# A change to a kernel

A Trainium2 kernel in raw Bass. Each change is traced through the code before it is run; then its result is given, and at the end why.

## The inputs

From the reference program:

~~~python
kernel_name = 'mk_vit_tower_d1_tok_img768_r4_f95233'
~~~

The reference program's inputs, by name, type and shape:

~~~text
x: float32 [64, 3, 96, 96]
L0_tok_proj_w: float32 [192, 768]
L0_tok_proj_b: float32 [192]
L0_tok_cls_token: float32 [1, 1, 192]
L0_tok_pos_embedding: float32 [1, 37, 192]
L0_attn_W_lin: float32 [576, 192]
L0_attn_b_lin: float32 [576]
L0_attn_conv_w: float32 [576, 1, 3]
L0_attn_conv_b: float32 [576]
L0_attn_W_out: float32 [192, 192]
L0_attn_b_out: float32 [192]
L0_attn_h_param: float32 [2, 192, 512]
L0_attn_win_b: float32 [1, 192, 1]
L0_attn_alphas: float32 [1, 192, 1]
L0_attn_Bmat: float32 [2, 1, 192, 1]
L0_ffn_weights_in: float32 [21, 192]
L0_ffn_weights_out: float32 [21, 192]
~~~

## The kernel

This version passes the check below.

~~~python
from contextlib import ExitStack
import numpy as np
import concourse.bass as bass
from concourse import mybir
F32 = mybir.dt.float32
ALU = mybir.AluOpType
ACT = mybir.ActivationFunctionType
AX_X = mybir.AxisListType.X
IMAGES = 64
CHANNELS_IN, SIDE, PATCH = 3, 96, 16
PATCHES = (SIDE // PATCH) ** 2
SEQ = PATCHES + 1
POS = 40
TILE_IMAGES = 3
ROWS = TILE_IMAGES * POS
TILES = -(-IMAGES // TILE_IMAGES)
SLOTS = TILES * TILE_IMAGES
D = 192
KDIM = CHANNELS_IN * PATCH * PATCH
KCH = KDIM // 128
GROUPS = 3
DG = D // GROUPS
ORDERS = 2
ZC = (ORDERS + 1) * D
ZCH = [(c, min(128, ZC - c)) for c in range(0, ZC, 128)]
EPS = 1e-5
MAXLEN = 512
NODES = 21
TREE = 31
BATCH = 4
USLOTS = 3 * BATCH
STEPS = [list(range(t, min(t + BATCH, TILES))) for t in range(0, TILES, BATCH)]
SPARE_STEPS = [3, 5]
PITCH = 2 * POS
STRIP = (DG - 1) * PITCH + POS
BLK = 8
NBLK = DG // BLK
LATE = 3
HALVES = [sum(STEPS[:LATE], []), sum(STEPS[LATE:], [])]
def build(nc, xT, wproj, posb, wlinA, wlinB, convw, woutA, woutB, filt, fpar, lags, ident, wffi, wffo, out):
    ctx = ExitStack()
    with ctx:
        def sb(name, shape):
            return ctx.enter_context(nc.sbuf_tensor(name, shape, F32))
        def sem(name):
            return ctx.enter_context(nc.semaphore(name))
        bank = [ctx.enter_context(nc.psum_tensor(f"bank{i}", [128, 512], F32)) for i in range(8)]
        ident_sb = sb("ident_sb", [128, 128])
        wproj_sb = sb("wproj_sb", [128, KCH, D])
        pos_sb = sb("pos_sb", [ROWS, D])
        wlinA_sb = sb("wlinA_sb", [128, ZC])
        wlinB_sb = sb("wlinB_sb", [128, ZC])
        convw_sb = sb("convw_sb", [128, len(ZCH), 4])
        woutA_sb = sb("woutA_sb", [128, D])
        woutB_sb = sb("woutB_sb", [128, D])
        wffi_sb = sb("wffi_sb", [128, 2, NODES])
        wffo_sb = sb("wffo_sb", [128, D])
        neghalf = sb("neghalf", [ROWS, BATCH])
        xbuf = sb("xbuf", [128, BATCH, KCH * ROWS])
        h = sb("h", [ROWS, TILES, D])
        u = sb("u", [ROWS, USLOTS, D])
        stats = sb("stats", [ROWS, 2, 6])
        mv = sb("mv", [ROWS, TILES, 2])
        vareps = sb("vareps", [ROWS, BATCH])
        rstd = sb("rstd", [ROWS, TILES])
        uTA = sb("uTA", [128, 2, BATCH * ROWS])
        uTB = sb("uTB", [128, 2, BATCH * ROWS])
        zc = sb("zc", [128, 2, len(ZCH), BATCH * ROWS])
        nmax = sb("nmax", [ROWS, TILES, ORDERS])
        esum = sb("esum", [ROWS, TILES, ORDERS])
        rsum = sb("rsum", [ROWS, TILES, ORDERS])
        stage = sb("stage", [ROWS, BATCH, GROUPS, ORDERS + 1, DG])
        posb_sb = stage[:, 0].rearrange("p g a d -> p (g a d)")[:, 0:2 * D].rearrange("p (a d) -> p a d", a=2)
        X3 = sb("X3", [ROWS, SLOTS, ORDERS + 1, DG])
        filt_sb = sb("filt_sb", [128, 2, ORDERS, 2 * POS])
        fpar_sb = sb("fpar_sb", [128, 2, 4])
        lags_sb = sb("lags_sb", [128, POS])
        env = sb("env", [128, 2, POS])
        fabs = sb("fabs", [128, 2, ORDERS, POS])
        rnorm = sb("rnorm", [128, ORDERS, POS])
        ones_sb = sb("ones_sb", [128, 128])
        scratch = nc.dram_tensor("filter_rows", [ORDERS, D + 1, PITCH], F32, kind="Internal").ap()
        toep0_sb = sb("toep0_sb", [128, DG * ROWS])
        toep = [toep0_sb[0:ROWS, :].rearrange("p (a b) -> p a b", b=ROWS), sb("toep1_sb", [ROWS, DG, ROWS])]
        late_slots = SLOTS - -(-STRIP // ((ORDERS + 1) * DG))
        strip = [toep[1][:, :, :].rearrange("p a b -> p (a b)")[:, 0:STRIP],
                 X3[:, late_slots:, :, :].rearrange("p b a d -> p (b a d)")[:, 0:STRIP]]
        xflat = xbuf[:, :, :].rearrange("p a b -> p (a b)")
        AHEAD = DG * ROWS // (KCH * ROWS)
        def images(t):
            if t < BATCH:
                return xbuf[:, t, :]
            if t < BATCH + AHEAD:
                return toep0_sb[:, (t - BATCH) * KCH * ROWS:(t - BATCH + 1) * KCH * ROWS]
            return xbuf[:, (t - AHEAD) % BATCH, :]
        def images_free(queue, t):
            if t >= BATCH + AHEAD:
                before = t - AHEAD - BATCH if t < AHEAD + 2 * BATCH else t - BATCH
                queue.wait_ge(tok_ready, before + 1)
        zflat = zc[:, 0].rearrange("p a b -> p (a b)")
        ytmp = [zflat[0:ROWS, k * 512:(k + 1) * 512].rearrange("p (b d) -> p b d", d=BLK) for k in range(2)]
        spare = xflat[0:ROWS, 4 * ROWS:4 * ROWS + BATCH * (ORDERS + 1) * D].rearrange(
            "p (t g a d) -> p t g a d", t=BATCH, g=GROUPS, a=ORDERS + 1)
        vTA = [xflat[:, k * ROWS:(k + 1) * ROWS] for k in range(2)]
        vTB = [xflat[:, (2 + k) * ROWS:(3 + k) * ROWS] for k in range(2)]
        n2TA, n2TB = uTA, uTB
        tflat = toep0_sb[0:ROWS, :]
        used = [0]
        def part(n):
            used[0] += n
            return tflat[:, used[0] - n:used[0]]
        act_ = [part(len(ts) * NODES).rearrange("p (t n) -> p t n", n=NODES) for ts in HALVES]
        sgn = [part(len(ts) * 15).rearrange("p (t n) -> p t n", n=15) for ts in HALVES]
        reach = [part(len(ts) * (TREE + 1)).rearrange("p (t n) -> p t n", n=TREE + 1) for ts in HALVES]
        coef = [part(len(ts) * (TREE + 1)).rearrange("p (t n) -> p t n", n=TREE + 1) for ts in HALVES]
        q = [part(len(ts) * 8).rearrange("p (t n) -> p t n", n=8) for ts in HALVES]
        last = [part(len(ts) * 6).rearrange("p (t n) -> p t n", n=6) for ts in HALVES]
        sums = [part(len(ts) * 2).rearrange("p (t n) -> p t n", n=2) for ts in HALVES]
        coefT = sb("coefT", [128, 2, BATCH * ROWS])
        warm = coefT[:, :, :].rearrange("p a b -> p (a b)")
        WARM_START, WARM_MOVE = 2, (3, 3, 4, 2)
        warm_ready = sem("warm_ready")
        w_first = [sem(f"w_first{k}") for k in range(2)]
        w_pos = sem("w_pos")
        w_rest = sem("w_rest")
        w_late = sem("w_late")
        w_filt = sem("w_filt")
        x_in = [sem(f"x_in{t}") for t in range(TILES)]
        const_ready = sem("const_ready")
        ones_ready = sem("ones_ready")
        pos_ready = sem("pos_ready")
        tok_ready = sem("tok_ready")
        h_ready = sem("h_ready")
        st_ready = sem("st_ready")
        mv_ready = sem("mv_ready")
        ve_ready = sem("ve_ready")
        rstd_ready = sem("rstd_ready")
        u_ready = sem("u_ready")
        uT_ready = sem("uT_ready")
        uT_copied = sem("uT_copied")
        z_ready = sem("z_ready")
        tap2_ready = sem("tap2_ready")
        tap1_ready = sem("tap1_ready")
        zc_ready = sem("zc_ready")
        xs_ready = sem("xs_ready")
        v_ready = sem("v_ready")
        max_ready = sem("max_ready")
        exp_ready = sem("exp_ready")
        rsum_ready = sem("rsum_ready")
        gate_ready = sem("gate_ready")
        gate_last = sem("gate_last")
        vtok_ready = sem("vtok_ready")
        moved = [sem(f"moved{k}") for k in range(4)]
        moved_pool = sem("moved_pool")
        moved_act = sem("moved_act")
        env_exp = sem("env_exp")
        filt_step = sem("filt_step")
        norm_all = sem("norm_all")
        filt_saved = sem("filt_saved")
        toep_made = sem("toep_made")
        toep_in = [sem(f"toep_in{i}") for i in range(ORDERS)]
        y_ready = sem("y_ready")
        gated = sem("gated")
        v_added = sem("v_added")
        wout_ready = sem("wout_ready")
        vT_ready = sem("vT_ready")
        vT_copied = sem("vT_copied")
        o_ready = sem("o_ready")
        h2_ready = sem("h2_ready")
        st2_ready = sem("st2_ready")
        mv2_ready = sem("mv2_ready")
        ve2_ready = sem("ve2_ready")
        rstd2_ready = sem("rstd2_ready")
        n2_ready = sem("n2_ready")
        n2T_ready = sem("n2T_ready")
        n2T_copied = sem("n2T_copied")
        logit_ready = sem("logit_ready")
        gelu_ready = sem("gelu_ready")
        tree = sem("tree")
        coef_ready = sem("coef_ready")
        cT_ready = sem("cT_ready")
        cT_copied = sem("cT_copied")
        ffn_ready = sem("ffn_ready")
        f_copied = sem("f_copied")
        out_early = sem("out_early")
        out_ready = sem("out_ready")
        stored = sem("stored")
        BACK = {1: [0], 2: [1], 3: [2, 3]}
        BLOCKS_AT = {(2 + n // 3, n % 3 * 2): [n] for n in range(ORDERS * GROUPS)}
        def back(g, c):
            return [STEPS[g][k] for k in BACK.get(c, []) if 0 <= g and k < len(STEPS[g])]
        def at(g, k):
            return STEPS[g][k:k + 1] if 0 <= g < len(STEPS) and k >= 0 else []
        def pairs_of(g):
            return list(range(STEPS[g][0] // 2, STEPS[g][-1] // 2 + 1))
        def turned_in(g, c):
            return pairs_of(g)[c - 2:c - 1] if g < len(STEPS) and c >= 2 else []
        def turned_behind(t):
            p = (t - BATCH - 3) // BATCH * 2 + (t - BATCH - 3) % BATCH
            return [p] if t >= BATCH + 3 and (t - BATCH - 3) % BATCH < 2 else []
        def logits_behind(t):
            return [t // BATCH - 2] if t >= 2 * BATCH and t % BATCH == 1 else []
        PAIRS = [[ts[k], ts[k + 1]] for ts in STEPS for k in range(0, len(ts), 2)]
        def staged(t):
            return (spare if t // BATCH in SPARE_STEPS else stage)[:, t % BATCH:]
        def slot_free(queue, t):
            step = t // BATCH
            if step == SPARE_STEPS[0]:
                queue.wait_ge(tok_ready, TILES)
            elif step:
                p = (t - BATCH * (2 if step > SPARE_STEPS[0] else 1)) // 2
                queue.wait_ge(moved[p % 4], 16 * len(PARTS) * (p // 4 + 1))
        def strips(queue, i):
            queue.wait_ge(filt_saved, 16 * 3)
            for g in range(GROUPS):
                src = bass.AP(scratch.tensor, (i * (D + 1) + g * DG + 1) * PITCH - (POS - SEQ), [[1, POS], [1, STRIP]])
                queue.dma_start(strip[i][g * POS:(g + 1) * POS, :], src).then_inc(toep_in[i], 16)
        EARLY = LATE * BATCH // 2
        f_sb = [toep[1][:, :, :].rearrange("p a b -> p (a b)")[:, k * 2 * D:(k + 1) * 2 * D] for k in range(EARLY)]
        def f_rows(p):
            return h[:, 2 * p:2 * p + 2].rearrange("p t d -> p (t d)")
        def added(queue, p):
            if p < EARLY:
                queue.wait_ge(out_early, p + 1)
            else:
                queue.wait_ge(out_ready, p - EARLY + 1)
        PARTS = [(j, g) for j in range(TILE_IMAGES) for g in range(GROUPS)]
        POOL_PARTS = {len(PAIRS) - 3: 3, len(PAIRS) - 2: 3, len(PAIRS) - 1: 3}
        ACT_PARTS = {len(PAIRS) - 2: 3, len(PAIRS) - 1: 3}
        SP_PARTS = {p: len(PARTS) - POOL_PARTS.get(p, 0) - ACT_PARTS.get(p, 0) for p in range(len(PAIRS))}
        DVE_SCALES = STEPS[-2][0]
        def move(queue, p, parts, signal):
            if 2 * p < DVE_SCALES:
                queue.wait_ge(gate_ready, 2 * p + 2)
            else:
                queue.wait_ge(gate_last, 2 * p + 2 - DVE_SCALES)
            queue.wait_ge(vtok_ready, 2 * p + 2)
            t0 = 2 * p
            if TILE_IMAGES * (t0 + 2) > late_slots:
                queue.wait_ge(toep_made, ORDERS * GROUPS)
            for j, g in parts:
                queue.dma_start(
                    X3[g * POS:(g + 1) * POS, TILE_IMAGES * t0 + j:TILE_IMAGES * (t0 + 1) + j + 1:TILE_IMAGES]
                    .rearrange("p b a d -> p b (a d)"),
                    staged(t0)[j * POS:(j + 1) * POS, 0:2, g].rearrange("p t a d -> p t (a d)"),
                ).then_inc(signal, 16)
        def f_bank(p):
            return bank[(3, 0, 1, 4)[p % 4]]
        def cT_bank(g):
            return bank[5 if g % 2 else 7]
        THREE = len(ZCH) * (len(STEPS) - 2)
        def z_bank(n):
            return bank[4 + n % 2] if n < THREE else bank[(0, 4, 5)[(n - THREE) % 3]]
        def v_bank(t):
            return bank[1 if t % 2 else 7]
        def xs_bank(t):
            return bank[3 if t % 2 else 6]
        def tok_bank(t):
            return bank[t % 2 if t < 2 * BATCH else 0]
        def y_block(n):
            return bank[[0, 1, 4, 5][n % 4]][0:ROWS, :].rearrange("p (b d) -> p b d", d=BLK)
        block = ctx.enter_context(nc.Block())
        @block.sync
        def _(sp):
            sp.dma_start(wproj_sb[:, 0:KCH // 2, :], wproj[:, 0:KCH // 2]).then_inc(w_first[0], 16)
            def load(t):
                sp.dma_start(images(t), xT[t]).then_inc(x_in[t], 16)
            load(0)
            sp.dma_start(wproj_sb[:, KCH // 2:, :], wproj[:, KCH // 2:]).then_inc(w_first[1], 16)
            sp.dma_start(posb_sb, posb).then_inc(w_pos, 16)
            for t in STEPS[0][1:]:
                load(t)
            for dst, src in ((ident_sb[:, :], ident), (wlinA_sb[:, :], wlinA), (wlinB_sb[:, :], wlinB),
                             (convw_sb[:, :, :], convw)):
                sp.dma_start(dst, src).then_inc(w_rest, 16)
            for t in range(BATCH, BATCH + AHEAD):
                load(t)
            for dst, src in ((woutA_sb[:, :], woutA), (woutB_sb[:, :], woutB),
                             (wffi_sb[:, :, :], wffi), (wffo_sb[:, :], wffo)):
                sp.dma_start(dst, src).then_inc(w_late, 16)
            sp.wait_ge(filt_step, 9)
            rows = scratch.rearrange("i r l -> r i l")
            sp.dma_start(rows[1:129], filt_sb[:, 0]).then_inc(filt_saved, 16)
            sp.dma_start(rows[129:D + 1], filt_sb[0:64, 1]).then_inc(filt_saved, 16)
            sp.dma_start(rows[0:1], filt_sb[127:128, 1]).then_inc(filt_saved, 16)
            for i in range(ORDERS):
                strips(sp, i)
            for p in range(len(PAIRS)):
                move(sp, p, PARTS[:SP_PARTS[p]], moved[p % 4])
            for p in range(len(PAIRS)):
                added(sp, p)
                sp.dma_start(out[:, 2 * p:2 * p + 2, :], h[:, 2 * p:2 * p + 2, :]).then_inc(stored, 16)
            sp.wait_ge(stored, 16 * len(PAIRS))
        @block.gpsimd
        def _(pool):
            for dst, src in ((filt_sb[:, :, :, :], filt), (fpar_sb[:, :, :], fpar), (lags_sb[:, :], lags)):
                pool.dma_start(dst, src).then_inc(w_filt, 16)
            nc.gpsimd.memset(neghalf[:, :], -0.5).then_inc(const_ready, 1)
            nc.gpsimd.memset(zc[:, :, :, :], 0.0).then_inc(const_ready, 1)
            nc.gpsimd.memset(ones_sb[:, :], 1.0).then_inc(const_ready, 1)
            def rsqrt(g, mv_sem, ve_sem, out_sem):
                ts = STEPS[g]
                pool.wait_ge(mv_sem, ts[-1] + 1)
                nc.gpsimd.tensor_scalar(vareps[:, 0:len(ts)], mv[:, ts[0]:ts[-1] + 1, 1], EPS, None,
                                        ALU.add).then_inc(ve_sem, 1)
                pool.wait_ge(ve_sem, g + 1)
                nc.gpsimd.tensor_tensor(rstd[:, ts[0]:ts[-1] + 1], vareps[:, 0:len(ts)], neghalf[:, 0:len(ts)],
                                        ALU.pow).then_inc(out_sem, 1)
            pool.wait_ge(const_ready, 3)
            rsqrt(0, mv_ready, ve_ready, rstd_ready)
            rsqrt(1, mv_ready, ve_ready, rstd_ready)
            rsqrt(2, mv_ready, ve_ready, rstd_ready)
            def softmax_scale(t):
                pool.wait_ge(exp_ready, 2 * t + 2)
                pool.wait_ge(rsum_ready, t + 1)
                for i in range(ORDERS):
                    s = staged(t)[:, 0, :, i, :]
                    ins = nc.gpsimd.tensor_scalar(s, s, rsum[:, t, i:i + 1], None, ALU.mult)
                ins.then_inc(gate_ready, 1)
            for g in range(len(STEPS)):
                if STEPS[g][0] < DVE_SCALES:
                    for t in STEPS[g]:
                        if g + 3 < len(STEPS) and t == STEPS[g][len(STEPS[g + 3]) - 1]:
                            rsqrt(g + 3, mv_ready, ve_ready, rstd_ready)
                        softmax_scale(t)
            for p, n in POOL_PARTS.items():
                move(pool, p, PARTS[len(PARTS) - n:], moved_pool)
            for g in range(len(STEPS)):
                rsqrt(g, mv2_ready, ve2_ready, rstd2_ready)
            for p in range(EARLY):
                pool.wait_ge(f_copied, p + 1)
                nc.gpsimd.tensor_tensor(f_rows(p), f_rows(p), f_sb[p], ALU.add).then_inc(out_early, 1)
        @block.scalar
        def _(act):
            def evac_T(src, pair, ready, copied, dstA, dstB):
                act.wait_ge(ready, pair + 1)
                half, c = 2 * pair // BATCH % 2, (2 * pair % BATCH) * ROWS
                nc.scalar.copy(dstA[:, half, c:c + 2 * ROWS], src[0:128, 0:2 * ROWS]).then_inc(copied, 1)
                nc.scalar.copy(dstB[0:64, half, c:c + 2 * ROWS], src[0:64, 2 * ROWS:4 * ROWS]).then_inc(copied, 1)
            act.wait_ge(w_filt, 16 * 3)
            for c in range(2):
                nc.scalar.activation(env[:, c], lags_sb[:, :], ACT.Exp, scale=fpar_sb[:, c, 0:1]).then_inc(env_exp, 1)
            act.wait_ge(w_rest, 16 * 4)
            act.wait_ge(const_ready, 3)
            def last_tap(g, c):
                n = len(ZCH) * g + c
                m, imgs = ZCH[c][1], len(STEPS[g]) * TILE_IMAGES
                act.wait_ge(z_ready, n + 1)
                if g >= 2 and c == 0:
                    act.wait_ge(v_ready, STEPS[g - 1][0])
                dst = zc[0:m, g % 2, c, 0:imgs * POS].rearrange("p (b l) -> p b l", l=POS)[:, :, 0:SEQ]
                src = z_bank(n)[0:m, 0:imgs * SEQ].rearrange("p (b l) -> p b l", l=SEQ)
                nc.scalar.activation(dst, src, ACT.Identity, bias=convw_sb[0:m, c, 3:4],
                                     scale=convw_sb[0:m, c, 2:3]).then_inc(tap2_ready, 1)
            def blocks(n):
                i, g = divmod(n, GROUPS)
                act.wait_ge(toep_in[i], 16 * GROUPS)
                if i:
                    act.wait_ge(toep_made, GROUPS)
                else:
                    act.wait_ge(tok_ready, BATCH + AHEAD)
                src = bass.AP(strip[i].tensor, strip[i].offset + POS - 1,
                              [list(strip[i].ap[0]), [PITCH, DG], [-1, POS]])
                nc.scalar.activation(toep[i][:, :, g * POS:(g + 1) * POS], src, ACT.Identity,
                                     scale=lags_sb[0:ROWS, SEQ + g:SEQ + g + 1]).then_inc(toep_made, 1)
            def exponentials(t):
                act.wait_ge(max_ready, t + 1)
                slot_free(act, t)
                for i in range(ORDERS):
                    nc.scalar.activation(
                        staged(t)[:, 0, :, i, :],
                        xs_bank(t)[0:ROWS, i * D:(i + 1) * D].rearrange("p (g d) -> p g d", g=GROUPS),
                        ACT.Exp, bias=nmax[:, t, i:i + 1], accum_out=esum[:, t, i:i + 1]).then_inc(exp_ready, 1)
            def u_evac(p):
                evac_T(bank[2], p, uT_ready, uT_copied, uTA, uTB)
            def load(t):
                images_free(act, t)
                act.dma_start(images(t), xT[t]).then_inc(x_in[t], 16)
            for t in range(BATCH + AHEAD, AHEAD + 2 * BATCH):
                load(t)
            for p in pairs_of(0):
                u_evac(p)
            for g in range(len(STEPS) + 1):
                for c in range(len(ZCH)):
                    if g < len(STEPS):
                        last_tap(g, c)
                    for p in turned_in(g + 1, c):
                        u_evac(p)
                    for n in BLOCKS_AT.get((g, c), []):
                        blocks(n)
                    for t in back(g - 1, c - 1 if len(STEPS) - 2 <= g < len(STEPS) else c):
                        exponentials(t)
                    for t in at(g + 3, c - 1):
                        if t >= AHEAD + 2 * BATCH:
                            load(t)
            for p, n in ACT_PARTS.items():
                move(act, p, PARTS[SP_PARTS[p]:SP_PARTS[p] + n], moved_act)
            def vT_evac(t):
                act.wait_ge(vT_ready, t + 1)
                if t >= 2:
                    act.wait_ge(o_ready, t - 1)
                src = bank[t % 2][0:64, 0:3 * ROWS].rearrange("p (j g l) -> p g j l", g=GROUPS, j=TILE_IMAGES)
                for g, dst in enumerate((vTA[t % 2][0:64], vTA[t % 2][64:128], vTB[t % 2][0:64])):
                    nc.scalar.copy(dst.rearrange("p (j l) -> p j l", j=TILE_IMAGES), src[:, g]).then_inc(vT_copied, 1)
            def n2_evac(p):
                evac_T(bank[2], p, n2T_ready, n2T_copied, n2TA, n2TB)
            def gelu(k):
                act.wait_ge(logit_ready, k + 1)
                n = len(HALVES[k])
                logits = bank[3 if k == 0 else 6][0:ROWS, 0:n * NODES].rearrange("p (t n) -> p t n", n=NODES)
                nc.scalar.activation(act_[k], logits, ACT.Gelu).then_inc(gelu_ready, 1)
            def c_evac(g):
                act.wait_ge(cT_ready, g + 1)
                if g >= 2:
                    act.wait_ge(ffn_ready, 2 * (g - 1))
                n = len(STEPS[g]) * ROWS
                nc.scalar.copy(coefT[0:NODES, g % 2, 0:n], cT_bank(g)[0:NODES, 0:n]).then_inc(cT_copied, 1)
            for t in range(TILES):
                vT_evac(t)
                for p in turned_behind(t):
                    n2_evac(p)
                if LATE - 1 in logits_behind(t):
                    gelu(0)
            for p in range(sum(len(turned_behind(t)) for t in range(TILES)), len(PAIRS)):
                n2_evac(p)
            gelu(1)
            c_evac(0)
            for g in range(LATE):
                if g + 1 < LATE:
                    c_evac(g + 1)
                for p in pairs_of(g):
                    act.wait_ge(ffn_ready, p + 1)
                    nc.scalar.copy(f_sb[p], f_bank(p)[0:ROWS, 0:2 * D]).then_inc(f_copied, 1)
            for g in range(LATE, len(STEPS)):
                c_evac(g)
        @block.vector
        def _(dve):
            def tt(o, a, b, op):
                return nc.vector.tensor_tensor(o, a, b, op)
            nc.vector.memset(warm, 0.0).then_inc(warm_ready, 1)
            nc.vector.memset(uTB[64:128, :, :], 0.0).then_inc(ones_ready, 1)
            dve.wait_ge(ones_ready, 1)
            nc.vector.memset(uTB[64:65, :, :], 1.0).then_inc(ones_ready, 1)
            dve.wait_ge(w_pos, 16)
            tt(pos_sb[:, :], posb_sb[:, 0], posb_sb[:, 1], ALU.add).then_inc(pos_ready, 1)
            dve.wait_ge(pos_ready, 1)
            def moments(t, h_sem, st_sem, mv_sem):
                dve.wait_ge(h_sem, t + 1)
                nc.vector.bn_stats(stats[:, t % 2], h[:, t]).then_inc(st_sem, 1)
                dve.wait_ge(st_sem, t + 1)
                nc.vector.bn_aggr(mv[:, t], stats[:, t % 2]).then_inc(mv_sem, 1)
            def embed(t):
                dve.wait_ge(tok_ready, t + 1)
                tt(h[:, t], tok_bank(t)[0:ROWS, 0:D], pos_sb[:, :], ALU.add).then_inc(h_ready, 1)
                moments(t, h_ready, st_ready, mv_ready)
            def normalise(ts, rstd_sem, out_sem):
                for t in ts:
                    dve.wait_ge(rstd_sem, t // BATCH + 1)
                    nc.vector.tensor_scalar(u[:, t % USLOTS], h[:, t], mv[:, t, 0:1], rstd[:, t:t + 1],
                                            ALU.subtract, ALU.mult).then_inc(out_sem, 1)
            def first_taps(g, c):
                n = len(ZCH) * g + c
                m, imgs = ZCH[c][1], len(STEPS[g]) * TILE_IMAGES
                dst = zc[0:m, g % 2, c, 0:imgs * POS].rearrange("p (b l) -> p b l", l=POS)
                src = z_bank(n)[0:m, 0:imgs * SEQ].rearrange("p (b l) -> p b l", l=SEQ)
                dve.wait_ge(tap2_ready, n + 1)
                nc.vector.scalar_tensor_tensor(dst[:, :, 1:SEQ], src[:, :, 0:SEQ - 1], convw_sb[0:m, c, 1:2],
                                               dst[:, :, 1:SEQ], ALU.mult, ALU.add).then_inc(tap1_ready, 1)
                dve.wait_ge(tap1_ready, n + 1)
                nc.vector.scalar_tensor_tensor(dst[:, :, 2:SEQ], src[:, :, 0:SEQ - 2], convw_sb[0:m, c, 0:1],
                                               dst[:, :, 2:SEQ], ALU.mult, ALU.add).then_inc(zc_ready, 1)
            def maxima_and_v(t):
                dve.wait_ge(xs_ready, t + 1)
                nc.vector.tensor_reduce(nmax[:, t, :], xs_bank(t)[0:ROWS, 0:2 * D].rearrange("p (a d) -> p a d", a=2),
                                        AX_X, ALU.max, negate=True).then_inc(max_ready, 1)
                dve.wait_ge(v_ready, t + 1)
                slot_free(dve, t)
                tt(staged(t)[:, 0, :, ORDERS, :], v_bank(t)[0:ROWS, 0:D].rearrange("p (g d) -> p g d", g=GROUPS),
                   u[:, t % USLOTS].rearrange("p (g d) -> p g d", g=GROUPS), ALU.add).then_inc(vtok_ready, 1)
            def inverse_sums(t):
                dve.wait_ge(exp_ready, 2 * t + 2)
                nc.vector.reciprocal(rsum[:, t, :], esum[:, t, :]).then_inc(rsum_ready, 1)
            f = filt_sb[:, :, :, 0:SEQ]
            done = [0]
            def step(*made):
                for ins in made:
                    ins.then_inc(filt_step, 1)
                    done[0] += 1
                dve.wait_ge(filt_step, done[0])
            def filters_windowed():
                fa = fabs[:, :, :, 0:SEQ]
                dve.wait_ge(w_filt, 16 * 3)
                dve.wait_ge(env_exp, 2)
                step(*(nc.vector.scalar_tensor_tensor(
                    f[:, c], env[:, c, 0:SEQ].unsqueeze(1).broadcast_to([128, ORDERS, SEQ]), fpar_sb[:, c, 1:2],
                    f[:, c], ALU.add, ALU.mult) for c in range(2)))
                step(nc.vector.tensor_scalar(fa.rearrange("p c i l -> p (c i) l"),
                                             f.rearrange("p c i l -> p (c i) l"), -1.0, None, ALU.mult))
                step(tt(fa.rearrange("p c i l -> p (c i) l"), fa.rearrange("p c i l -> p (c i) l"),
                        f.rearrange("p c i l -> p (c i) l"), ALU.max))
            def filters_normed():
                dve.wait_ge(norm_all, 1)
                sums_ = bank[3][0:128, 0:ORDERS * SEQ].rearrange("p (i l) -> p i l", i=ORDERS)
                step(nc.vector.reciprocal(rnorm[:, :, 0:SEQ], sums_))
                step(*(tt(f[:, c], f[:, c], rnorm[:, :, 0:SEQ], ALU.mult) for c in range(2)))
                step(*(tt(f[:, c, :, SEQ - 1:SEQ], f[:, c, :, SEQ - 1:SEQ], fpar_sb[:, c, 2:4].unsqueeze(2), ALU.add) for c in range(2)))
            for t in STEPS[0]:
                embed(t)
            filters_windowed()
            normalise(STEPS[0], rstd_ready, u_ready)
            for t in STEPS[1][:2]:
                embed(t)
            filters_normed()
            for t in STEPS[1][2:]:
                embed(t)
            for g in range(len(STEPS) + 1):
                for c in range(len(ZCH)):
                    if g < len(STEPS):
                        first_taps(g, c)
                    for t in at(g + 1, 2 * c - 2) + at(g + 1, 2 * c - 1) if c else []:
                        if t >= USLOTS:
                            dve.wait_ge(vtok_ready, t - USLOTS + 1)
                        normalise([t], rstd_ready, u_ready)
                    for t in back(g - 1, c - 1):
                        inverse_sums(t)
                        if t >= DVE_SCALES:
                            dve.wait_ge(rsum_ready, t + 1)
                            for i in range(ORDERS):
                                e = staged(t)[:, 0, :, i, :]
                                ins = nc.vector.tensor_scalar(e, e, rsum[:, t, i:i + 1], None, ALU.mult)
                            ins.then_inc(gate_last, 1)
                    for t in back(g - 1, c):
                        maxima_and_v(t)
                    for t in at(g + 2, c):
                        embed(t)
            dve.wait_ge(w_late, 16 * 4)
            tt(woutA_sb[:, 0:128], woutA_sb[:, 0:128], ident_sb[:, :], ALU.add).then_inc(wout_ready, 1)
            tt(woutB_sb[0:64, 128:D], woutB_sb[0:64, 128:D], ident_sb[0:64, 0:64], ALU.add).then_inc(wout_ready, 1)
            for k in range(2):
                nc.vector.memset(vTB[k][64:128, :], 0.0).then_inc(wout_ready, 1)
            dve.wait_ge(wout_ready, 4)
            for k in range(2):
                nc.vector.memset(vTB[k][64:65, :], 1.0).then_inc(wout_ready, 1)
            n = 0
            for i in range(ORDERS):
                for k in range(NBLK):
                    dve.wait_ge(y_ready, n + 1)
                    gate = X3[:, 0:IMAGES, i, k * BLK:(k + 1) * BLK]
                    v = X3[:, 0:IMAGES, ORDERS, k * BLK:(k + 1) * BLK]
                    y = y_block(n)
                    tt(ytmp[n % 2], y, gate, ALU.mult).then_inc(gated, 1)
                    dve.wait_ge(gated, n + 1)
                    tt(v, v, ytmp[n % 2], ALU.add).then_inc(v_added, 1)
                    n += 1
            def residual(ts):
                for t in ts:
                    dve.wait_ge(o_ready, t + 1)
                    tt(h[:, t], bank[4 + t % 2][0:ROWS, 0:D], h[:, t], ALU.add).then_inc(h2_ready, 1)
                    moments(t, h2_ready, st2_ready, mv2_ready)
            steps = [0]
            FIRST_WALK = LATE * BATCH + BATCH + 2
            def link(ins):
                ins.then_inc(tree, 1)
                steps[0] += 1
                dve.wait_ge(tree, steps[0])
            def walk(k, part):
                ts = HALVES[k]
                a, s, r, c, qq = act_[k], sgn[k], reach[k], coef[k], q[k]
                nl = NODES - 1
                if part == 0:
                    dve.wait_ge(gelu_ready, k + 1)
                    logits = bank[3 if k == 0 else 6][0:ROWS, 0:len(ts) * NODES].rearrange("p (t n) -> p t n", n=NODES)
                    link(nc.vector.tensor_scalar(s, logits[:, :, 0:15], 0.0, None, ALU.is_gt))
                    nc.vector.tensor_copy(r[:, :, 2:3], s[:, :, 0:1])
                    nc.vector.tensor_scalar(r[:, :, 1:2], s[:, :, 0:1], -1.0, 1.0, ALU.mult, ALU.add)
                    link(tt(c[:, :, 2:3], a[:, :, 0:1], s[:, :, 0:1], ALU.mult))
                    link(tt(c[:, :, 1:2], a[:, :, 0:1], c[:, :, 2:3], ALU.subtract))
                elif part < 4:
                    lo, hi = 2 ** part - 1, 2 ** (part + 1) - 1
                    w = hi - lo
                    right = slice(2 * lo + 2, 2 * hi + 1, 2)
                    left = slice(2 * lo + 1, 2 * hi, 2)
                    tt(r[:, :, right], r[:, :, lo:hi], s[:, :, lo:hi], ALU.mult)
                    link(tt(qq[:, :, 0:w], r[:, :, lo:hi], a[:, :, lo:hi], ALU.mult))
                    tt(r[:, :, left], r[:, :, lo:hi], r[:, :, right], ALU.subtract)
                    link(tt(c[:, :, right], qq[:, :, 0:w], s[:, :, lo:hi], ALU.mult))
                    link(tt(c[:, :, left], qq[:, :, 0:w], c[:, :, right], ALU.subtract))
                elif part == 4:
                    nc.vector.tensor_reduce(sums[k][:, :, 0:1], c[:, :, nl:TREE], AX_X, ALU.add)
                    link(nc.vector.tensor_reduce(sums[k][:, :, 1:2], r[:, :, nl:TREE], AX_X, ALU.add))
                    link(nc.vector.tensor_copy(r[:, :, nl:nl + 1], sums[k][:, :, 1:2]))
                    link(tt(last[k], r[:, :, 15:NODES], a[:, :, 15:NODES], ALU.mult))
                else:
                    link(nc.vector.tensor_reduce(sums[k][:, :, 1:2], last[k], AX_X, ALU.add))
                    link(tt(sums[k][:, :, 0:1], sums[k][:, :, 0:1], sums[k][:, :, 1:2], ALU.add))
                    link(nc.vector.scalar_tensor_tensor(c[:, :, nl:nl + 1], a[:, :, nl:nl + 1], 5.0,
                                                        sums[k][:, :, 0:1], ALU.mult, ALU.add))
                    nc.vector.memset(c[:, :, 0:1], 0.0).then_inc(coef_ready, 1)
            for t in range(TILES):
                residual([t])
                if t and t % BATCH == 0:
                    g = t // BATCH - 1
                    if g >= 3:
                        dve.wait_ge(n2T_ready, STEPS[g - 3][-1] // 2 + 1)
                    normalise(STEPS[g], rstd2_ready, n2_ready)
                if t >= FIRST_WALK:
                    walk(0, t - FIRST_WALK)
            normalise(STEPS[-1], rstd2_ready, n2_ready)
            for part in range(TILES - FIRST_WALK, 6):
                walk(0, part)
            for part in range(6):
                walk(1, part)
            for p in range(EARLY, len(PAIRS)):
                dve.wait_ge(ffn_ready, p + 1)
                tt(f_rows(p), f_bank(p)[0:ROWS, 0:2 * D], f_rows(p), ALU.add).then_inc(out_ready, 1)
        @block.tensor
        def _(pe):
            mm = nc.tensor.matmul
            def warm_up(n, width=512, into=2):
                for _ in range(n):
                    mm(bank[into][:, 0:width], warm[:, 0:128], warm[:, 0:width], start=True, stop=True)
            pe.wait_ge(warm_ready, 1)
            warm_up(WARM_START)
            def embed(t):
                pe.wait_ge(x_in[t], 16)
                if t >= 2 * BATCH:
                    pe.wait_ge(h_ready, t)
                elif t >= 2:
                    pe.wait_ge(h_ready, t - 1)
                for c in range(KCH):
                    if t == 0 and c == KCH // 2:
                        pe.wait_ge(w_first[1], 16)
                    ins = mm(tok_bank(t)[0:ROWS, 0:D], images(t)[:, c * ROWS:(c + 1) * ROWS],
                             wproj_sb[:, c, :], start=(c == 0), stop=(c == KCH - 1))
                ins.then_inc(tok_ready, 1)
            def turn(p, src_sem, ready, copied):
                pe.wait_ge(src_sem, 2 * p + 2)
                if p:
                    pe.wait_ge(copied, 2 * p)
                for k in range(2):
                    s = u[:, (2 * p + k) % USLOTS, :]
                    nc.tensor.transpose(bank[2][0:128, k * ROWS:(k + 1) * ROWS], s[:, 0:128], ident_sb[0:ROWS, 0:ROWS])
                for k in range(2):
                    s = u[:, (2 * p + k) % USLOTS, :]
                    ins = nc.tensor.transpose(bank[2][0:64, (2 + k) * ROWS:(3 + k) * ROWS], s[:, 128:D],
                                              ident_sb[0:ROWS, 0:ROWS])
                ins.then_inc(ready, 1)
            def in_project(g, c):
                n = len(ZCH) * g + c
                (c0, m), imgs = ZCH[c], len(STEPS[g]) * TILE_IMAGES
                pe.wait_ge(uT_copied, STEPS[g][-1] + 1)
                if n == THREE:
                    pe.wait_ge(h_ready, TILES)
                elif n >= 2:
                    pe.wait_ge(zc_ready, n - 2 if n > THREE else n - 1)
                dst = z_bank(n)[0:m, 0:imgs * SEQ].rearrange("p (b l) -> p b l", l=SEQ)
                for w, src, rows, a in ((wlinA_sb, uTA, 128, True), (wlinB_sb, uTB, 128, False)):
                    rhs = src[0:rows, g % 2, 0:imgs * POS].rearrange("p (b l) -> p b l", l=POS)[:, :, 0:SEQ]
                    ins = mm(dst, w[0:rows, c0:c0 + m], rhs, start=a, stop=not a)
                ins.then_inc(z_ready, 1)
            def turn_back(t):
                g = t // BATCH
                pe.wait_ge(zc_ready, len(ZCH) * (g + 1))
                if t >= 2:
                    pe.wait_ge(exp_ready, 2 * (t - 1))
                    pe.wait_ge(vtok_ready, t - 1)
                cols = slice((t % BATCH) * ROWS, (t % BATCH + 1) * ROWS)
                for c in range(3):
                    ins = nc.tensor.transpose(xs_bank(t)[0:ROWS, c * 128:(c + 1) * 128],
                                              zc[:, g % 2, c, cols], ident_sb[:, :])
                ins.then_inc(xs_ready, 1)
                nc.tensor.transpose(v_bank(t)[0:ROWS, 0:128], zc[:, g % 2, 3, cols], ident_sb[:, :])
                nc.tensor.transpose(v_bank(t)[0:ROWS, 128:D], zc[0:64, g % 2, 4, cols],
                                    ident_sb[0:64, 0:64]).then_inc(v_ready, 1)
            pe.wait_ge(w_first[0], 16)
            for t in STEPS[0]:
                embed(t)
            embed(STEPS[1][0])
            pe.wait_ge(filt_step, 4)
            pe.wait_ge(const_ready, 3)
            for c in range(2):
                ins = mm(bank[3][0:128, 0:ORDERS * SEQ].rearrange("p (i l) -> p i l", i=ORDERS), ones_sb[:, :],
                         fabs[:, c, :, 0:SEQ], start=(c == 0), stop=(c == 1))
            ins.then_inc(norm_all, 1)
            for t in STEPS[1][1:]:
                embed(t)
            pe.wait_ge(w_rest, 16 * 4)
            pe.wait_ge(ones_ready, 2)
            for p in range(2):
                turn(p, u_ready, uT_ready, uT_copied)
            for g in range(len(STEPS) + 1):
                for c in range(len(ZCH)):
                    if g < len(STEPS):
                        in_project(g, c)
                    for p in turned_in(g + 1, c):
                        turn(p, u_ready, uT_ready, uT_copied)
                    for t in back(g - 1, c):
                        turn_back(t)
                    for t in at(g + 2, c):
                        embed(t)
            warm_up(WARM_MOVE[0])
            for k in range(2):
                pe.wait_ge(gate_last, TILES - DVE_SCALES - 1 + k)
                warm_up(WARM_MOVE[k + 1])
            for k in (3, 0, 1, 2):
                if k == (len(PAIRS) - 1) % 4:
                    warm_up(WARM_MOVE[3])
                pe.wait_ge(moved[k], 16 * sum(SP_PARTS[p] for p in range(k, len(PAIRS), 4)))
            pe.wait_ge(moved_pool, 16 * sum(POOL_PARTS.values()))
            pe.wait_ge(moved_act, 16 * sum(ACT_PARTS.values()))
            n = 0
            for i in range(ORDERS):
                pe.wait_ge(toep_made, GROUPS * (i + 1))
                for k in range(NBLK):
                    if n >= 4:
                        pe.wait_ge(gated, n - 3)
                    if i:
                        pe.wait_ge(v_added, k + 1)
                    for j in range(BLK):
                        d, wide = k * BLK + j, min(2, BLK - j)
                        ins = mm(y_block(n)[:, :, j:j + wide], toep[i][:, d, :],
                                 X3[:, 0:IMAGES, ORDERS, d:d + wide], start=True, stop=True)
                    ins.then_inc(y_ready, 1)
                    n += 1
            warm_up(1)
            pe.wait_ge(v_added, n)
            pe.wait_ge(wout_ready, 6)
            def v_turn(t):
                if t >= 2:
                    pe.wait_ge(vT_copied, 3 * (t - 1))
                for j in range(TILE_IMAGES):
                    ins = nc.tensor.transpose(bank[t % 2][0:64, j * ROWS:(j + 1) * ROWS],
                                              X3[:, TILE_IMAGES * t + j, ORDERS, :], ident_sb[0:ROWS, 0:ROWS])
                ins.then_inc(vT_ready, 1)
            def project(t):
                pe.wait_ge(vT_copied, 3 * (t + 1))
                if t >= 2:
                    pe.wait_ge(h2_ready, t - 1)
                mm(bank[4 + t % 2][0:ROWS, 0:D], vTA[t % 2], woutA_sb[:, :], start=True, stop=False)
                mm(bank[4 + t % 2][0:ROWS, 0:D], vTB[t % 2], woutB_sb[:, :], start=False, stop=True).then_inc(o_ready, 1)
            def logits(g):
                pe.wait_ge(n2T_copied, STEPS[g][-1] + 1)
                half = 0 if g < LATE else 1
                for t in STEPS[g]:
                    o = (t - HALVES[half][0]) * NODES
                    dst = bank[3 if half == 0 else 6][0:ROWS, o:o + NODES]
                    c = (t % BATCH) * ROWS
                    mm(dst, n2TA[:, g % 2, c:c + ROWS], wffi_sb[:, 0, :], start=True, stop=False)
                    ins = mm(dst, n2TB[:, g % 2, c:c + ROWS], wffi_sb[:, 1, :], start=False, stop=True)
                if g in (LATE - 1, len(STEPS) - 1):
                    ins.then_inc(logit_ready, 1)
            def c_turn(g):
                half = 0 if g < LATE else 1
                pe.wait_ge(coef_ready, half + 1)
                if g >= 2:
                    pe.wait_ge(cT_copied, g - 1)
                for k, t in enumerate(STEPS[g]):
                    ins = nc.tensor.transpose(cT_bank(g)[0:NODES, k * ROWS:(k + 1) * ROWS],
                                              coef[half][:, t - HALVES[half][0], 0:NODES], ident_sb[0:ROWS, 0:ROWS])
                ins.then_inc(cT_ready, 1)
            def tree_out(g):
                pe.wait_ge(cT_copied, g + 1)
                for k, p in enumerate(pairs_of(g)):
                    if p >= 4:
                        if p - 4 < EARLY:
                            pe.wait_ge(f_copied, p - 3)
                        else:
                            pe.wait_ge(out_ready, p - 3 - EARLY)
                    for m in range(2):
                        ins = mm(f_bank(p)[0:ROWS, m * D:(m + 1) * D],
                                 coefT[:, g % 2, (2 * k + m) * ROWS:(2 * k + m + 1) * ROWS],
                                 wffo_sb[:, :], start=True, stop=True)
                    ins.then_inc(ffn_ready, 1)
            turned = 0
            for t in range(TILES):
                v_turn(t)
                if t:
                    project(t - 1)
                if t == TILES - 1:
                    project(t)
                for p in turned_behind(t):
                    turn(p, n2_ready, n2T_ready, n2T_copied)
                    turned += 1
                for g in logits_behind(t):
                    logits(g)
            for g in range(TILES // BATCH - 1, len(STEPS)):
                for p in pairs_of(g):
                    if p >= turned:
                        warm_up(1, 256, into=7)
                        turn(p, n2_ready, n2T_ready, n2T_copied)
                warm_up(1, 256, into=7)
                logits(g)
            for lot in (range(LATE), range(LATE, len(STEPS))):
                c_turn(lot[0])
                for g in lot:
                    if g + 1 in lot:
                        c_turn(g + 1)
                    tree_out(g)
_SHAPE_OUT = [ROWS, TILES, D]
def _laid_out(i):
    a = {k: np.asarray(v) for k, v in i.items()}
    side = SIDE // PATCH
    f = np.float32
    p = a["x"].reshape(IMAGES, CHANNELS_IN, side, PATCH, side, PATCH).transpose(0, 2, 4, 1, 3, 5)
    x = np.zeros((SLOTS, POS, KDIM), f)
    x[:IMAGES, 1:SEQ] = p.reshape(IMAGES, PATCHES, KDIM)
    xT = x.reshape(TILES, ROWS, KCH, 128).transpose(0, 3, 2, 1).reshape(TILES, 128, KCH * ROWS)
    wproj = a["L0_tok_proj_w"].T.reshape(KCH, 128, D).transpose(1, 0, 2)
    posb = np.zeros((TILE_IMAGES, POS, 2, D), f)
    posb[:, :SEQ, 0] = a["L0_tok_pos_embedding"][0]
    posb[:, 0, 1] = a["L0_tok_cls_token"][0, 0]
    posb[:, 1:SEQ, 1] = a["L0_tok_proj_b"]
    wl = a["L0_attn_W_lin"].T
    wlinB = np.zeros((128, ZC), f)
    wlinB[:64], wlinB[64] = wl[128:], a["L0_attn_b_lin"]
    cw = np.zeros((len(ZCH) * 128, 4), f)
    cw[:ZC, 0:3], cw[:ZC, 3] = a["L0_attn_conv_w"][:, 0], a["L0_attn_conv_b"]
    convw = cw.reshape(len(ZCH), 128, 4).transpose(1, 0, 2)
    wo = a["L0_attn_W_out"].T
    woutB = np.zeros((128, D), f)
    woutB[:64], woutB[64] = wo[128:], a["L0_attn_b_out"]
    filt = np.zeros((2 * 128, ORDERS, 2 * POS), f)
    filt[:D, :, 0:SEQ] = a["L0_attn_h_param"][:, :, :SEQ].transpose(1, 0, 2)[:, :, ::-1]
    fpar = np.zeros((2 * 128, 4), f)
    fpar[:D, 0], fpar[:D, 1] = a["L0_attn_alphas"].reshape(D), a["L0_attn_win_b"].reshape(D)
    fpar[:D, 2:4] = a["L0_attn_Bmat"].reshape(ORDERS, D).T
    lags = np.zeros((128, POS), f)
    lags[:, :SEQ] = (np.arange(SEQ, dtype=f) / f(MAXLEN - 1)).astype(f)[::-1]
    lags[:ROWS, SEQ:] = np.arange(ROWS)[:, None] // POS == np.arange(GROUPS)
    wi = np.zeros((256, NODES), f)
    wi[:D] = a["L0_ffn_weights_in"].T
    wffi = wi.reshape(2, 128, NODES).transpose(1, 0, 2)
    return dict(xT=xT, wproj=wproj, posb=posb.reshape(ROWS, 2, D), wlinA=wl[:128], wlinB=wlinB, convw=convw,
                woutA=wo[:128], woutB=woutB,
                filt=filt.reshape(2, 128, ORDERS, 2 * POS).transpose(1, 0, 2, 3),
                fpar=fpar.reshape(2, 128, 4).transpose(1, 0, 2), lags=lags, ident=np.eye(128, dtype=f), wffi=wffi,
                wffo=np.concatenate([a["L0_ffn_weights_out"], np.zeros((128 - NODES, D), f)]))
def kernel(**inputs):
    import concourse.bacc as bacc
    from concourse.bass_utils import run_bass_kernel_spmd
    nc = bacc.Bacc("TRN2", target_bir_lowering=False, num_devices=1)
    arrays, args = {}, []
    for name, a in _laid_out(inputs).items():
        a = np.ascontiguousarray(a)
        arrays[f"in_{name}"] = a
        args.append(nc.dram_tensor(f"in_{name}", a.shape, F32, kind="ExternalInput").ap())
    out = nc.dram_tensor("out_rows", _SHAPE_OUT, F32, kind="ExternalOutput").ap()
    build(nc, *args, out)
    r = run_bass_kernel_spmd(nc, [arrays], core_ids=[0])
    rows = r.results[0]["out_rows"].reshape(TILE_IMAGES, POS, TILES, D).transpose(2, 0, 1, 3)
    return rows.reshape(SLOTS, POS, D)[:IMAGES, :SEQ]
~~~

## The check

Each version is built for the chip and then run in the instruction-level simulator with its race detector on. The run must end, and the outputs must be finite and agree with the reference within bounds. A version can fail by a data race, a semaphore race, a deadlock, NaN or inf, wrong values, a read of memory that it has not written, or a refusal by the build. The simulator fills memory that was never written with NaN and refuses most reads of bytes that still belong to an earlier tile.

## Change 1, to the kernel above

~~~diff
--- before.py
+++ after.py
@@ -80,6 +80,7 @@
         rnorm = sb("rnorm", [128, ORDERS, POS])
         ones_sb = sb("ones_sb", [128, 128])
         scratch = nc.dram_tensor("filter_rows", [ORDERS, D + 1, PITCH], F32, kind="Internal").ap()
+        tokens = nc.dram_tensor("token_rows", [SLOTS * POS, GROUPS * (ORDERS + 1) * DG], F32, kind="Internal").ap()
         toep0_sb = sb("toep0_sb", [128, DG * ROWS])
         toep = [toep0_sb[0:ROWS, :].rearrange("p (a b) -> p a b", b=ROWS), sb("toep1_sb", [ROWS, DG, ROWS])]
         late_slots = SLOTS - -(-STRIP // ((ORDERS + 1) * DG))
@@ -118,7 +119,7 @@
         sums = [part(len(ts) * 2).rearrange("p (t n) -> p t n", n=2) for ts in HALVES]
         coefT = sb("coefT", [128, 2, BATCH * ROWS])
         warm = coefT[:, :, :].rearrange("p a b -> p (a b)")
-        WARM_START, WARM_MOVE = 2, (3, 3, 4, 2)
+        WARM_START, WARM_MOVE = 2, (2, 2, 2, 1)
         warm_ready = sem("warm_ready")
         w_first = [sem(f"w_first{k}") for k in range(2)]
         w_pos = sem("w_pos")
@@ -150,7 +151,8 @@
         gate_ready = sem("gate_ready")
         gate_last = sem("gate_last")
         vtok_ready = sem("vtok_ready")
-        moved = [sem(f"moved{k}") for k in range(4)]
+        written = [sem(f"written{p}") for p in range(TILES // 2)]
+        moved = sem("moved")
         moved_pool = sem("moved_pool")
         moved_act = sem("moved_act")
         env_exp = sem("env_exp")
@@ -186,7 +188,7 @@
         out_ready = sem("out_ready")
         stored = sem("stored")
         BACK = {1: [0], 2: [1], 3: [2, 3]}
-        BLOCKS_AT = {(2 + n // 3, n % 3 * 2): [n] for n in range(ORDERS * GROUPS)}
+        BLOCKS_AT = {(1, 1): [0], (2, 0): [1], (2, 1): [2], (3, 0): [3], (3, 1): [4], (4, 0): [5]}
         def back(g, c):
             return [STEPS[g][k] for k in BACK.get(c, []) if 0 <= g and k < len(STEPS[g])]
         def at(g, k):
@@ -209,7 +211,7 @@
                 queue.wait_ge(tok_ready, TILES)
             elif step:
                 p = (t - BATCH * (2 if step > SPARE_STEPS[0] else 1)) // 2
-                queue.wait_ge(moved[p % 4], 16 * len(PARTS) * (p // 4 + 1))
+                queue.wait_ge(written[p], 16)
         def strips(queue, i):
             queue.wait_ge(filt_saved, 16 * 3)
             for g in range(GROUPS):
@@ -225,19 +227,34 @@
             else:
                 queue.wait_ge(out_ready, p - EARLY + 1)
         PARTS = [(j, g) for j in range(TILE_IMAGES) for g in range(GROUPS)]
-        POOL_PARTS = {len(PAIRS) - 3: 3, len(PAIRS) - 2: 3, len(PAIRS) - 1: 3}
-        ACT_PARTS = {len(PAIRS) - 2: 3, len(PAIRS) - 1: 3}
-        SP_PARTS = {p: len(PARTS) - POOL_PARTS.get(p, 0) - ACT_PARTS.get(p, 0) for p in range(len(PAIRS))}
+        LAST = len(PAIRS) - 1
+        SP_LAST, ACT_LAST, POOL_LAST = PARTS[:2], PARTS[2:6], PARTS[6:]
         DVE_SCALES = STEPS[-2][0]
-        def move(queue, p, parts, signal):
+        def staged_both(queue, p):
             if 2 * p < DVE_SCALES:
                 queue.wait_ge(gate_ready, 2 * p + 2)
             else:
                 queue.wait_ge(gate_last, 2 * p + 2 - DVE_SCALES)
             queue.wait_ge(vtok_ready, 2 * p + 2)
-            t0 = 2 * p
-            if TILE_IMAGES * (t0 + 2) > late_slots:
+        ROW = GROUPS * (ORDERS + 1) * DG
+        def write_rows(queue, p):
+            staged_both(queue, p)
+            dst = bass.AP(tokens.tensor, 2 * p * ROWS * ROW, [[ROW, ROWS], [ROWS * ROW, 2], [1, ROW]])
+            queue.dma_start(dst, staged(2 * p)[:, 0:2].rearrange("p t g a d -> p t (g a d)")).then_inc(written[p], 16)
+        def read_rows(queue, p):
+            queue.wait_ge(written[p], 16)
+            s0, n = 2 * p * TILE_IMAGES, 2 * TILE_IMAGES
+            if s0 + n > late_slots:
                 queue.wait_ge(toep_made, ORDERS * GROUPS)
+            for g in range(GROUPS):
+                src = bass.AP(tokens.tensor, s0 * POS * ROW + g * (ORDERS + 1) * DG,
+                              [[ROW, POS], [POS * ROW, n], [1, (ORDERS + 1) * DG]])
+                queue.dma_start(X3[g * POS:(g + 1) * POS, s0:s0 + n].rearrange("p b a d -> p b (a d)"),
+                                src).then_inc(moved, 16)
+        def move_last(queue, parts, signal):
+            staged_both(queue, LAST)
+            queue.wait_ge(toep_made, ORDERS * GROUPS)
+            t0 = 2 * LAST
             for j, g in parts:
                 queue.dma_start(
                     X3[g * POS:(g + 1) * POS, TILE_IMAGES * t0 + j:TILE_IMAGES * (t0 + 1) + j + 1:TILE_IMAGES]
@@ -285,8 +302,10 @@
             sp.dma_start(rows[0:1], filt_sb[127:128, 1]).then_inc(filt_saved, 16)
             for i in range(ORDERS):
                 strips(sp, i)
-            for p in range(len(PAIRS)):
-                move(sp, p, PARTS[:SP_PARTS[p]], moved[p % 4])
+            for p in range(LAST):
+                write_rows(sp, p)
+                read_rows(sp, p)
+            move_last(sp, SP_LAST, moved)
             for p in range(len(PAIRS)):
                 added(sp, p)
                 sp.dma_start(out[:, 2 * p:2 * p + 2, :], h[:, 2 * p:2 * p + 2, :]).then_inc(stored, 16)
@@ -323,8 +342,7 @@
                         if g + 3 < len(STEPS) and t == STEPS[g][len(STEPS[g + 3]) - 1]:
                             rsqrt(g + 3, mv_ready, ve_ready, rstd_ready)
                         softmax_scale(t)
-            for p, n in POOL_PARTS.items():
-                move(pool, p, PARTS[len(PARTS) - n:], moved_pool)
+            move_last(pool, POOL_LAST, moved_pool)
             for g in range(len(STEPS)):
                 rsqrt(g, mv2_ready, ve2_ready, rstd2_ready)
             for p in range(EARLY):
@@ -393,8 +411,7 @@
                     for t in at(g + 3, c - 1):
                         if t >= AHEAD + 2 * BATCH:
                             load(t)
-            for p, n in ACT_PARTS.items():
-                move(act, p, PARTS[SP_PARTS[p]:SP_PARTS[p] + n], moved_act)
+            move_last(act, ACT_LAST, moved_act)
             def vT_evac(t):
                 act.wait_ge(vT_ready, t + 1)
                 if t >= 2:
@@ -702,12 +719,11 @@
             for k in range(2):
                 pe.wait_ge(gate_last, TILES - DVE_SCALES - 1 + k)
                 warm_up(WARM_MOVE[k + 1])
-            for k in (3, 0, 1, 2):
-                if k == (len(PAIRS) - 1) % 4:
-                    warm_up(WARM_MOVE[3])
-                pe.wait_ge(moved[k], 16 * sum(SP_PARTS[p] for p in range(k, len(PAIRS), 4)))
-            pe.wait_ge(moved_pool, 16 * sum(POOL_PARTS.values()))
-            pe.wait_ge(moved_act, 16 * sum(ACT_PARTS.values()))
+            pe.wait_ge(moved, 16 * GROUPS * LAST)
+            warm_up(WARM_MOVE[3])
+            pe.wait_ge(moved, 16 * (GROUPS * LAST + len(SP_LAST)))
+            pe.wait_ge(moved_pool, 16 * len(POOL_LAST))
+            pe.wait_ge(moved_act, 16 * len(ACT_LAST))
             n = 0
             for i in range(ORDERS):
                 pe.wait_ge(toep_made, GROUPS * (i + 1))
~~~

### Trace

1. The diff in order.
 - New DRAM tensor `tokens` of `[SLOTS * POS, 576]` = `[2640, 576]`.
 - `WARM_MOVE` becomes (2, 2, 2, 1), which changes dummy matmul counts into bank 2.
 - `moved[0..3]` is replaced by `written[0..10]` and one `moved`.
 - `BLOCKS_AT` moves the ACT Toeplitz blocks to (1,1), (2,0), (2,1), (3,0), (3,1), (4,0).
 - `slot_free` waits on `written[p]` ≥ 16.
 - `move` becomes `staged_both`, `write_rows`, `read_rows` and `move_last`.
 - SP runs write and read for pairs 0..9, then its 2 parts of pair 10. Pool and ACT run `move_last` with 3 and 4 parts.
 - PE waits on `moved` at 480, runs one `warm_up`, then waits at 512, then on `moved_pool` at 48 and `moved_act` at 64.

2. Constants. TILES = 22, SLOTS = 66, and the steps are 0-3, 4-7, 8-11, 12-15, 16-19, 20-21. There are 11 pairs, so LAST = 10. AHEAD = 7680 // 720 = 10. STRIP = 63*80+40 = 5080, which takes 27 slots of 192, so `late_slots` = 39. DVE_SCALES = 16.

3. Do the DRAM addresses agree? `write_rows` puts partition r of tile 2p+m at row (2p+m)*120 + r, with 576 contiguous values in g, a, d order. `read_rows` starts at row s0*40 with s0 = 6p, at column g*192, with `[[ROW, POS], [POS * ROW, n], [1, 192]]`. Slot s, position l gives row 40s+l, and for s = 3t+j this is 120t+40j+l, the row that was written. For p = 0 it covers rows 0..239; for p = 9, rows 2160..2399. The destination `X3[g*40:(g+1)*40, s0:s0+6]` is [40, 6, 192], the same shape as the source. Partition steps stay in dim 0 on the SBUF side. The addresses match.

4. Could a read of `tokens` see bytes not yet landed? SP does `queue.wait_ge(written[p], 16)` between the two. Each `written[p]` has exactly one DMA, so 16 is its full count, and the Trainium skill's DMA page says that the full increment means that the data has landed. Pairs use disjoint rows. That line closes it.

5. Is staging complete before it is written out? Pairs 0..7 wait `gate_ready` ≥ 2p+2 (2 to 16), and pairs 8..10 wait `gate_last` ≥ 2, 4, 6. Both also wait `vtok_ready` ≥ 2p+2. The exponentials fill a = 0, 1 over 120 partitions and the v add fills a = 2, so all 576 columns are written.

6. Is a staging slot reused too soon? Tiles 4..7 wait pairs 0, 0, 1, 1. Tiles 8..11 wait pairs 2, 2, 3, 3. Tiles 12..15 use `spare` and wait `tok_ready` 22. Tiles 16..19 wait (t-8)//2 = 4, 4, 5, 5, which are the step 2 tiles in `stage`. Tiles 20, 21 wait pair 6, which held tiles 12, 13 in `spare`. For pairs 0..9 the DRAM write is now the only reader of these slots through DMA, and its completion is `written[p]`. Nothing is missed.

7. Strip overlap. `strip[1]` lies in X3 from slot 39. Pair 5 ends at slot 36. Pair 6 ends at 42 > 39, so it waits `toep_made` ≥ 6. `move_last` has the same wait unconditionally.

8. Can the earlier blocks hang ACT? Block 0 at (1,1) waits `tok_ready` ≥ 14. PE reaches `embed(13)` at the end of its (1,1), after `in_project(1,1)` and `turn_back(0)`. `embed(13)` waits `h_ready` ≥ 13, and DVE adds tile 12 at the end of (1,0), which needs only ACT's `last_tap(1,0)`, already issued. `turn_back(0)` waits `zc_ready` ≥ 5 only. `toep_in[0]` needs `filt_step` 9, made before the DVE loop, and SP's strips precede every move. ACT proceeds.

9. Block order. Blocks 0..2 finish before block 3, which waits `toep_made` ≥ 3 before overwriting `toep[1]`, home of `strip[0]`. Toep0 held images 4..13, whose last reader is counted by `tok_ready` 14. Block 5 at (4,0) precedes the step 4 exponentials at g = 5. Pair 6 on SP waits for block 5, while ACT before (4,0) needs only pairs 0..3. No cycle forms.

10. Does `move_last` cover every part? 2 + 4 + 3 = 9, as `PARTS[:2]`, `[2:6]`, `[6:]`. X3 slots 60..65 receive them, and the PE totals 48 and 64 are full counts on their own semaphores.

11. Now `moved`. SP issues 3 DMAs for each of 10 pairs, totalling 480, and then two more on the same semaphore through `move_last(sp, SP_LAST, moved)`, totalling 512. PE waits `pe.wait_ge(moved, 16 * GROUPS * LAST)` = 480. Can the last two DMAs contribute to that 480? Before issuing them SP waits `gate_last` ≥ 6, `vtok_ready` ≥ 22 and `toep_made` ≥ 6. None of these depends on completion of `read_rows(9)`. `written[9]` concerns the DRAM write, not `read_rows(9)`, which is issued after it.

12. Does the queue order close it? The DMA page says that completion is not FIFO per issuing engine, and warns that DMAs in flight sharing one semaphore can fill an intermediate count. With a pair 9 read part complete and the pair 10 parts adding part of their counts, the value can reach 480 while a read is outstanding. The wait can thus be met by different increments. Nor does PE's own order help, since SP does not wait on PE.

13. In the earlier code, were such partial waits ordered? `moved[p % 4]` separated pairs p and p+4, with staging reuse holding the later pair behind the earlier wait, and PE waited only on totals. That protection is absent at 480. The harm is not to data: only `warm_up(1)` lies between 480 and the total 512, and 512 is every increment, so matmuls see all of X3.

14. Remaining places. `warm_up` writes bank 2, whose earlier readers finished before this point, and `warm` is not overwritten until `c_evac`. Semaphores grow by 8, and no SBUF is added.

15. Weighing. Memory order, addresses and progress all hold. The one fault found is the intermediate wait of 480 on `moved`, reachable by unordered DMA increments of pair 10. It damages no value, so failure depends on the semaphore race check treating same-queue DMA completions as unordered, as the DMA page describes. The forecast is a semaphore race.

Verdict before the run: it fails with a semaphore race (chance of passing: 36 in 100).

### Result

The version failed with a semaphore race.

~~~text
SemaphoreRace: PE (I-2138) waits for semaphore $164 moved >= 480, which can be met by SP (I-93) (incremented it to 16), SP (I-94) (incremented it to 32), SP (I-95) (incremented it to 48), SP (I-100) (incremented it to 64), SP (I-101) (incremented it to 80), SP (I-102) (incremented it to 96), SP (I-107) (incremented it to 112), SP (I-108) (incremented it to 128), SP (I-109) (incremented it to 144), SP (I-114) (incremented it to 160), SP (I-115) (incremented it to 176), SP (I-116) (incremented it to 192), SP (I-121) (incremented it to 208), SP (I-122) (incremented it to 224), SP (I-123) (incremented it to 240), SP (I-128) (incremented it to 256), SP (I-129) (incremented it to 272), SP (I-130) (incremented it to 288), SP (I-136) (incremented it to 304), SP (I-137) (incremented it to 320), SP (I-138) (incremented it to 336), SP (I-144) (incremented it to 352), SP (I-145) (incremented it to 3
~~~

## Trying a fix

Steps 11 and 12 found it: the message's `moved >= 480` is PE's wait `16 * GROUPS * LAST`, which `move_last(sp, SP_LAST, moved)` can also feed. The message is cut before it names those two DMAs. They need a semaphore of their own.

~~~diff
--- before.py
+++ after.py
@@ -154,4 +154,5 @@
         written = [sem(f"written{p}") for p in range(TILES // 2)]
         moved = sem("moved")
+        moved_sp = sem("moved_sp")
         moved_pool = sem("moved_pool")
         moved_act = sem("moved_act")
@@ -306,5 +307,5 @@
                 write_rows(sp, p)
                 read_rows(sp, p)
-            move_last(sp, SP_LAST, moved)
+            move_last(sp, SP_LAST, moved_sp)
             for p in range(len(PAIRS)):
                 added(sp, p)
@@ -722,5 +723,5 @@
             pe.wait_ge(moved, 16 * GROUPS * LAST)
             warm_up(WARM_MOVE[3])
-            pe.wait_ge(moved, 16 * (GROUPS * LAST + len(SP_LAST)))
+            pe.wait_ge(moved_sp, 16 * len(SP_LAST))
             pe.wait_ge(moved_pool, 16 * len(POOL_LAST))
             pe.wait_ge(moved_act, 16 * len(ACT_LAST))
~~~

`moved` now receives exactly 30 increments of 16, so 480 is its full total, and `moved_sp` receives two, so 32 is its full total. Both waits precede the matmuls that read `X3`. One semaphore is added and no memory. The remaining risk is a second fault hidden by the first, in the `tokens` transfers or the earlier Toeplitz blocks; steps 3 to 9 show none, so passing is likely. Chance of passing: 90 in 100.

The patched version passed the check.

The pass confirms that separating the last two SP moves from `moved` removes the race. It does not show what the cut list held: that "those two DMAs" stood there is likely, not read. The patch cures the fault and adds no order between queues; it costs one semaphore and gives up no overlap and no part of the change. The three lines were tested only together. The patched version was not run on a chip.

## Why change 1 failed

Among DMA increments, one that a wait did not count is safe only when it is ordered after that wait or after the increments it counted. The Trainium skill's DMA page gives the reason: completion is not FIFO per issuing engine. Before the change PE waited only on totals. In the failing version only `warm_up(WARM_MOVE[3])` ran before the full total, so by the code only the checker objects.

The trace in hindsight. The forecast was right, and steps 11 and 12 decided it. The result settles the doubt left in step 15 for this wait: the check treats the increments of these DMAs from one queue on one semaphore as unordered. One clause of step 13 is false: `moved[p % 4]` does not separate pairs p and p+4, which share a semaphore. It separates four neighbouring pairs, and it is the staging waits that hold pair p+4 behind pair p. The forecast does not rest on that clause. Step 4's "Each `written[p]` has exactly one DMA" holds for `written[0]` to `written[9]` only: no DMA raises `written[10]`, and nothing waits on it. The pass of the patched version agrees with steps 3 to 10 on addresses, staging reuse and progress, in the simulator only.

To carry over. When a change merges DMA semaphores, compare each wait with the total of all increments that its semaphore receives. Where a wait is below that total, the later increments must be ordered after that wait, or after the increments that it counts, or go to a semaphore of their own, even if only dummy work follows the wait.
